# Layer 0 edge attributes: contiguous load into a two-slot staging buffer, then a ScalarE copy into the edge ring, with the semaphores reworked to match

A Trainium2 kernel in raw Bass, reviewed for correctness before it was run.

## The reference

~~~python
import numpy as np
import jax
import jax.numpy as jnp
def _softmax(x, axis=-1):
    return jax.nn.softmax(x, axis=axis)
def _gelu(x):
    return jax.nn.gelu(x, approximate=True)
def _silu(x):
    return jax.nn.silu(x)
def _sigmoid(x):
    return jax.nn.sigmoid(x)
def _layernorm(x, axis=-1, eps=1e-05):
    m = jnp.mean(x, axis=axis, keepdims=True)
    v = jnp.var(x, axis=axis, keepdims=True)
    return (x - m) / jnp.sqrt(v + eps)
def _scatter_add(tgt, idx, src, axis=0):
    return tgt.at[idx].add(src)
def _segment_sum(src, seg, n):
    return jax.ops.segment_sum(src, seg, n)
kernel_name = 'mk_gnn_resnorm_d2_gnn_r8_4248de'
def setup_inputs(seed: int=0):
    np.random.seed(seed)
    _w = jnp.asarray
    def _rec_inputs():
        import jax
        import jax.numpy as jnp
        _gk = jax.random.key(seed)
        x = -0.0001006 + 1 * jax.random.normal(jax.random.fold_in(_gk, 1), (12500, 48), jnp.float32)
        src = jax.random.randint(jax.random.fold_in(_gk, 2), (200000,), 0, 12500, jnp.int32)
        dst = jax.random.randint(jax.random.fold_in(_gk, 3), (200000,), 0, 12500, jnp.int32)
        _o = jnp.argsort(dst, stable=True)
        src = src[_o]
        dst = dst[_o]
        edge_attr_32 = 0.000189758 + 1.00013 * jax.random.normal(jax.random.fold_in(_gk, 12), (200000, 32), jnp.float32)
        edge_attr_48 = -4.21973e-05 + 0.999841 * jax.random.normal(jax.random.fold_in(_gk, 13), (200000, 48), jnp.float32)
        return (x, src, dst, edge_attr_32, edge_attr_48)
    x, src, dst, edge_attr_32, edge_attr_48 = _rec_inputs()
    def _L0_gnn_setup():
        import jax, jax.numpy as jnp
        import numpy as np
        N_NODES = 12500
        key = jax.random.key(seed)
        k1, k2, k3, k4, k5, k6 = jax.random.split(key, 6)
        node_dim, edge_dim, hidden = (48, 32, 128)
        E = 200000
        x = jax.random.normal(k1, (N_NODES, node_dim), dtype=jnp.float32)
        edge_index = jax.random.randint(k2, (2, E), 0, N_NODES, dtype=jnp.int64)
        edge_attr = jax.random.normal(k3, (E, edge_dim), dtype=jnp.float32)
        in_dim = 2 * node_dim + edge_dim
        s1 = 1.0 / np.sqrt(in_dim)
        s2 = 1.0 / np.sqrt(hidden)
        W1 = jax.random.uniform(k4, (in_dim, hidden), minval=-s1, maxval=s1, dtype=jnp.float32)
        b1 = jax.random.uniform(k5, (hidden,), minval=-s1, maxval=s1, dtype=jnp.float32)
        W2 = jax.random.uniform(k6, (hidden, node_dim), minval=-s2, maxval=s2, dtype=jnp.float32)
        b2 = jnp.zeros((node_dim,), dtype=jnp.float32)
        return {'x': x, 'edge_index': edge_index, 'edge_attr': edge_attr, 'W1': W1, 'b1': b1, 'W2': W2, 'b2': b2}
    _L0_gnn_all = _L0_gnn_setup()
    _L0_gnn_in = {k: v for k, v in _L0_gnn_all.items() if k in ('W1', 'b1', 'W2', 'b2')}
    del _L0_gnn_all
    def _L1_gnn_setup():
        import jax, jax.numpy as jnp
        import numpy as np
        N_NODES = 12500
        N_EDGES = 200000
        D_FEAT = 48
        key = jax.random.key(seed)
        k1, k2, k3, k4 = jax.random.split(key, 4)
        node_feat = jax.random.normal(k1, (N_NODES, D_FEAT), dtype=jnp.float32)
        edge_feat = jax.random.normal(k2, (N_EDGES, D_FEAT), dtype=jnp.float32)
        src = jax.random.randint(k3, (N_EDGES,), 0, N_NODES, dtype=jnp.int32)
        dst = jax.random.randint(k4, (N_EDGES,), 0, N_NODES, dtype=jnp.int32)
        eps = jnp.zeros((1,), dtype=jnp.float32)
        return {'node_feat': node_feat, 'edge_feat': edge_feat, 'src': src, 'dst': dst, 'eps': eps}
    _L1_gnn_all = _L1_gnn_setup()
    _L1_gnn_in = {k: v for k, v in _L1_gnn_all.items() if k in ('eps',)}
    del _L1_gnn_all
    return {'x': x, 'src': src, 'dst': dst, 'edge_attr_32': edge_attr_32, 'edge_attr_48': edge_attr_48, 'L0_gnn_W1': _L0_gnn_in['W1'], 'L0_gnn_b1': _L0_gnn_in['b1'], 'L0_gnn_W2': _L0_gnn_in['W2'], 'L0_gnn_b2': _L0_gnn_in['b2'], 'L1_gnn_eps': _L1_gnn_in['eps']}
def reference(x, src, dst, edge_attr_32, edge_attr_48, L0_gnn_W1, L0_gnn_b1, L0_gnn_W2, L0_gnn_b2, L1_gnn_eps):
    import jax
    import jax.numpy as jnp
    def _L0_gnn_ref(x, edge_index, edge_attr, W1, b1, W2, b2):
        import jax, jax.numpy as jnp
        import numpy as np
        N_NODES = 12500
        src, dst = (edge_index[0], edge_index[1])
        x_i = x[dst]
        x_j = x[src]
        tmp = jnp.concatenate([x_i, x_j, edge_attr], axis=1)
        h = jax.nn.relu(tmp @ W1 + b1)
        msg = h @ W2 + b2
        out = jax.ops.segment_sum(msg, dst, num_segments=N_NODES)
        return out
    def _L1_gnn_ref(node_feat, edge_feat, src, dst, eps):
        import jax, jax.numpy as jnp
        import numpy as np
        N_NODES = 12500
        N_EDGES = 200000
        D_FEAT = 48
        m = jax.nn.relu(node_feat[src] + edge_feat)
        neigh = jax.ops.segment_sum(m, dst, num_segments=N_NODES)
        return (1.0 + eps[0]) * node_feat + neigh
    edge_index = jnp.stack([src, dst])
    x = _layernorm(x + _L0_gnn_ref(x, edge_index, edge_attr_32, L0_gnn_W1, L0_gnn_b1, L0_gnn_W2, L0_gnn_b2), axis=-1)
    x = _layernorm(x + _L1_gnn_ref(x, edge_attr_48, src, dst, L1_gnn_eps), axis=-1)
    return x
_drawn_inputs = setup_inputs
def setup_inputs(seed=0):
    import zlib
    import numpy as np
    out = dict(_drawn_inputs(seed))
    spreads = {'L0_gnn_b2': (0.0, 0.1)}
    factors = {}
    for name, (base, spread) in spreads.items():
        noise = np.random.default_rng([zlib.crc32(name.encode()), seed]).standard_normal(out[name].shape)
        drawn = base * np.exp(spread * noise) if base else spread * noise
        out[name] = jnp.asarray(drawn.astype(out[name].dtype))
    for name, factor in factors.items():
        out[name] = (out[name] * factor).astype(out[name].dtype)
    return out
~~~

## The kernel before

This version passed the check below.

Parts that the change does not touch are left out, as marked.

~~~python
import math
from contextlib import ExitStack
import concourse.bass as bass
from concourse import mybir
F32 = mybir.dt.float32
F32R = mybir.dt.float32r
I32 = mybir.dt.int32
U32 = mybir.dt.uint32
ALU = mybir.AluOpType
ACT = mybir.ActivationFunctionType
AX = mybir.AxisListType
N = 12500
D = 48
DE = 32
H = 128
E = 200000
P = 128
TILES = 4
GE = P * TILES
UNROLL = 4
WIN = 48
GROUPS = -(-E // GE)
ITERS = -(-GROUPS // UNROLL)
LAST = GROUPS - 1 - (ITERS - 1) * UNROLL
SLOTS = ITERS * UNROLL
EPAD = SLOTS * GE
HALVES = SLOTS // 2
CHUNKS = 10
CN = N // CHUNKS
CB = 10
NP = CN // CB
PAIRS = SLOTS // 2
PARTS = 2
RING = 8
TALL = P // 2
SUMS = 2 * D + 1
MSGW = 100
HB = CB // 2
PIECES = 2 * CHUNKS
EARLY = CHUNKS - 1
NORM_ITER = ITERS - 1 - 2 * EARLY
ACCW = P * ITERS
XROWS = N + 1
TROWS = -(-(XROWS + P) // P) * P
NORM_EPS = 1e-5
PLACED = 3
BANKS = 4
SPLIT_X = 8
FIRST_PICK, LAST_PICK = SPLIT_X + PIECES // 4 + 1, 2 * ITERS - 3
SPLIT_X1 = LAST_PICK
LAST_HALVES = ((EARLY - 1, 1), (EARLY, 1))
ROUND = 1.5 * 2 ** 23
FIRST = 4
LISTED, SPLITS = 3, 4
SRC_AT = PIECES * HB * D - SLOTS * TILES
# ... lines 56 to 70 left out
def thirds_of(products):
    n = len(products)
    return [n * k // 3 - 1 for k in (1, 2, 3)] if n >= 3 else []
def plan_pairs(first, last):
    picks, units = [], {}
    for s in range(first, last, 4):
# ... lines 77 to 84 left out
AHEAD = 2
PLAN0, PRODUCTS0 = plan_pairs(FIRST_PICK, LAST_PICK)
PICK0_OF = {group: q for q, (group, _, _) in enumerate(PLAN0)}
PLAN, PRODUCTS = plan([(s, 10 if s < 0 else 8 if s < UNROLL * NORM_ITER else 7) for s in range(-AHEAD, GROUPS)], GROUPS - 1)
PICK_OF = {group: q for q, (group, _, _) in enumerate(PLAN)}
THIRDS0 = {u[k] for u in PRODUCTS0.values() for k in thirds_of(u)}
THIRDS = {u[k] for s, u in PRODUCTS.items() if s >= 0 for k in thirds_of(u)}
# ... lines 92 to 95 left out
def build(nc, x, xT, src_tiles, dst_tiles, dst_groups, e32, e48, w1, w2, b1, b2, eps, ident, iota, center, normed,
          src_rows, src_columns, places, earlier, spare, out):
    ctx = ExitStack()
    with ctx:
        def sb(name, shape, dt=F32):
            return ctx.enter_context(nc.sbuf_tensor(name, shape, dt))
        def pb(name, shape, dt=F32):
            return ctx.enter_context(nc.psum_tensor(name, shape, dt))
        def sem(name):
            return ctx.enter_context(nc.semaphore(name))
        def sems(name, n):
            return [sem(f"{name}{k}") for k in range(n)]
        rows_dram = nc.dram_tensor("rows_dram", (SLOTS, P), F32, kind="Internal").ap()
        x1_dram = nc.dram_tensor("x1_dram", (N, D), F32, kind="Internal").ap()
        table = [nc.dram_tensor(f"table{n}_dram", (TROWS, D), F32, kind="Internal").ap() for n in range(2)]
# ... lines 111 to 123 left out
        low = sb("low", [ITERS, UNROLL])
        high = sb("high", [ITERS, UNROLL])
        base = sb("base", [ITERS, UNROLL])
        wide = sb("wide", [ITERS, UNROLL])
        normed_sb = sb("normed_sb", [ITERS, 1])
        late = sb("late", [ITERS, UNROLL])
        base_row = sb("base_row", [1, SLOTS], I32)
        n_wide = sb("n_wide", [1, 1])
        n_wide_i = sb("n_wide_i", [1, 1], I32)
        rel = sb("rel", [P, SLOTS, TILES])
        dst_t = rel[:, :, :].rearrange("p g t -> p (g t)").bitcast(I32)
        idx = sb("idx", [P, 2, TILES], U32)
        edge = sb("edge", [P, RING, TILES, P])
        hot = sb("hot", [P, UNROLL, TILES, WIN], F32R)
        x_win = sb("x_win", [P, UNROLL, TALL])
        w_edge = sb("w_edge", [P, UNROLL, H])
        edgeT = sb("edgeT", [P, UNROLL, GE])
        hT = sb("hT", [H, 2, GE])
        by_slot = edgeT[:, :, :].rearrange("p u e -> p (u e)")
        e48_sb = by_slot[:, GE:GE + UNROLL * TILES * D].rearrange("p (u t f) -> p u t f", u=UNROLL, t=TILES)
        pre1 = by_slot[:, GE + UNROLL * TILES * D:GE + 2 * UNROLL * TILES * D].rearrange("p (u t f) -> p u t f", u=UNROLL, t=TILES)
        msg = sb("msg", [P, UNROLL, TILES, MSGW], F32R)
        places_sb = sb("places_sb", [NP, CHUNKS])
        at_place = sb("at_place", [NP, PLACED, CHUNKS, P], F32R)
        place_row = sb("place_row", [NP, PLACED, P])
        col_place = sb("col_place", [P, SLOTS])
        spread = col_place[0:ITERS, :].rearrange("p (q c) -> p q c", c=UNROLL)
        col_rest = sb("col_rest", [P, SLOTS])
        picked = sb("picked", [P, D, CB])
        x1_parts = sb("x1_parts", [NP, CHUNKS, PARTS, CB * D], F32R)
        acc = sb("acc", [P, ACCW])
        zero_table = acc[:, 0:TROWS // P * D]
        staged_sb = sb("staged_sb", [P, CN])
        staged = staged_sb[0:SUMS, :]
        feats = sb("feats", [NP, PIECES, HB * D])
        resid_sb = sb("resid_sb", [P, PIECES * HB * D])
        resid = resid_sb[0:NP, :].rearrange("p (c n) -> p c n", c=PIECES)
# ... lines 161 to 206 left out
        s_general = sem("s_general")
        s_passed = sem("s_passed")
        s_xT = sem("s_xT")
        s_x = sem("s_x")
        s_x1 = sem("s_x1")
        s_out = sem("s_out")
        s_iota = sem("s_iota")
        s_first_src = sem("s_first_src")
        s_src = sem("s_src")
        s_listed = sem("s_listed")
        s_rows_x = sem("s_rows_x")
        s_turned = sem("s_turned")
        s_rows = sem("s_rows")
        s_rows_dram = sem("s_rows_dram")
        s_rel = sem("s_rel")
        s_dst_again = sem("s_dst_again")
        N_CONST = 17
        def layer_sems(n):
            per_slot = {"edges": 2 if n else RING // 2, "rows": RING, "row": PLACED, **({} if n else {"window": UNROLL})}
            counts = ("onehot", "awin", "stat", "trans", "edgeT", "pre", "h", "msgp", "sum", "high", "msg", "seg", "acc",
                      "parts", "zeroed", "places", "third", "ten", "picked", "staged", "nodes",
                      "resid", "square", "var", "std", "rstd", "norm")
            return {**{w: sems(f"s{n}_{w}", k) for w, k in per_slot.items()}, **{w: sem(f"s{n}_{w}") for w in counts}}
        def general_sems(n):
            counts = ("zeroed", "table", "idx", "edges", "dst", "rows", "trans", "edgeT", "pre", "h", "msgp", "sum",
                      "msg", "row", "same", "merged", "addend", "added", "step")
            return {w: sem(f"g{n}_{w}") for w in counts}
        S0, S1 = layer_sems(0), layer_sems(1)
        G0, G1 = general_sems(0), general_sems(1)
        block = ctx.enter_context(nc.Block())
        def wait_group(eng, s, i, u, back=0):
            if UNROLL * i + u - back < 0:
                return
            eng.wait_ge(s, i * UNROLL + (u - back + 1))
        def wait_count(eng, s, h, per, n):
            if isinstance(h, int) and per * h + n <= 0:
                return
            eng.wait_ge(s, h * per + n)
# ... lines 245 to 301 left out
        def nodes_in_psum(piece):
            bank = ps_early if piece in LAST_HALVES else ps_nodes
            return bank[0:NP, 0:HB * D].unsqueeze(1)
        def chunks_of(nodes):
            return nodes.rearrange("p (c h) n -> p c (h n)", h=2)
        def by_chunk(sums):
            return sums[:, 0:N].rearrange("d (c n) -> d c n", c=CHUNKS)
        def by_node(dram):
            return dram.rearrange("(c p k) f -> p c (k f)", c=CHUNKS, p=NP)
        def store_chunk(sp, n, c):
            S, dram, nodes, done = ((S0, x1_dram, feats, s_x1), (S1, out, resid, s_out))[n]
            sp.wait_ge(S["norm"], number((c, 1), 1))
            sp.dma_start(by_node(dram)[:, bass.ds(c, 1)], chunks_of(nodes)[:, bass.ds(c, 1)]).then_inc(done, 16)
        @block.sync
        def _(sp):
            def load_e32(done, half, slot):
                sp.dma_start(edge[:, slot:slot + 2, :, 2 * D:P].rearrange("p g t f -> p (g t) f"),
                             e32[bass.ds(half, 1), :, :].rearrange("a p (t f) -> (a p) t f", f=DE)).then_inc(done, 16)
            def load_e48(done, half, slot):
                sp.dma_start(e48_sb[:, slot:slot + 2, :, :].rearrange("p g t f -> p (g t f)"),
                             e48[bass.ds(half, 1), :, :].rearrange("a p n -> (a p) n")).then_inc(done, 16)
            first = FIRST * UNROLL * TILES
            sp.dma_start(src_all[:, 0:first], src_tiles[:, 0:first]).then_inc(s_first_src, 16)
            sp.dma_start(dst_g, dst_groups).then_inc(s_dst_g, 16)
            sp.dma_start(dst_t, dst_tiles).then_inc(s_dst_t, 16)
            held = []
            def load_row(S, q, group):
                if q >= PLACED:
                    sp.wait_ge(S["places"], q - PLACED + 1)
                sp.dma_start(place_row[:, q % PLACED, :], rows_dram[group:group + 1, :].to_broadcast([NP, P])).then_inc(S["row"][q % PLACED], 16)
            def load_rows(steps):
                for q, (group, find, _) in enumerate(PLAN):
                    if find in steps:
                        load_row(S1, q, group)
            starts = []
            def loads0(p):
                i = p // 2
                if p % 2 == 0:
                    starts[:] = first_nodes(sp, held, "first", i)
                if p == 2 * LISTED + 6:
                    sp.wait_ge(s_rows, 1)
                    sp.dma_start(rows_dram.rearrange("(k p) e -> p k e", k=SPLITS), rows_sb.rearrange("p (k e) -> p k e", k=SPLITS)
                                 ).then_inc(s_rows_dram, 16)
                    sp.wait_ge(s_rows_dram, 16)
                for q, (group, find, _) in enumerate(PLAN0):
                    if find == p:
                        load_row(S0, q, group)
                wait_for(sp, S0["trans"], 2 * p - RING + 1)
                load_e32(S0["edges"][p % (RING // 2)], p, 2 * p % RING)
                wait_for(sp, S0["awin"], p - 2)
                for g in pair(p):
                    sp.dma_start(x_win[0:D, g % UNROLL, 0:WIN], xT[:, bass.ds(starts[g % UNROLL], WIN)]).then_inc(S0["window"][g % UNROLL], 16)
                if p in (4, 6):
                    for k in range(CHUNKS // 2 * (p // 2 - 2), CHUNKS // 2 * (p // 2 - 1)):
                        sp.dma_start(chunks_of(feats)[:, k:k + 1], by_node(x[0:N, :])[:, k:k + 1]).then_inc(s_rows_x, 16)
                stored = i - NORM_ITER - 6
                if p % 2 == 1 and stored >= 0 and stored % 2 == 0:
                    store_chunk(sp, 0, stored // 2)
            def loads1(i, c):
                if first_iteration(i):
                    sp.wait_ge(S0["pre"], GROUPS)
                for h in range(2):
                    wait_group(sp, S1["sum"], i, 2 * h + 1, back=UNROLL)
                    load_e48(S1["edges"][h], i * 2 + h, 2 * h)
                    if not first_iteration(i):
                        load_rows(range(i * UNROLL + 2 * h - 2, i * UNROLL + 2 * h))
                if first_iteration(i):
# ... lines 369 to 377 left out
            def windowed():
# ... lines 379 to 381 left out
                for c in range(CHUNKS):
                    sp.dma_start(by_chunk(acc[0:D, :])[:, bass.ds(c, 1), :], by_chunk(xT)[:, bass.ds(c, 1), :]).then_inc(s_xT, 16)
                first = FIRST * UNROLL * TILES
                sp.dma_start(src_all[:, first:], src_tiles[:, first:]).then_inc(s_src, 16)
                for p in range(3, HALVES):
                    loads0(p)
# ... lines 388 to 395 left out
            def general_layer(G, n):
                def loads(h):
                    wait_count(sp, G["added"], h, 32 * TILES, 0)
                    sp.dma_start(idx[:, 0:2, :].rearrange("p g t -> p (g t)"),
                                 src_tiles[:, bass.ds(h * 2 * TILES, 2 * TILES)]).then_inc(G["idx"], 16)
                    (load_e48 if n else load_e32)(G["edges"], h, 0)
                sp.wait_ge(G["zeroed"], 1)
# ... lines 403 to 407 left out
            def general():
                for u in range(UNROLL):
                    sp.wait_ge(S0["rows"][u], 16 * TILES)
                sp.dma_start(chunks_of(feats), by_node(x[0:N, :])).then_inc(s_x, 16)
                sp.wait_ge(s_rel, 1)
# ... lines 413 to 423 left out
        def _(pool):
            def gather(cols, rows_of, index, done):
                pool.indirect_dma_start(out=cols, out_offset=None, in_=rows_of,
                                        in_offset=bass.IndirectOffsetOnAxis(ap=index, axis=0)).then_inc(done, 16)
            def src_of(i, u, t):
                return src_all[:, (i * UNROLL + u) * TILES + t:(i * UNROLL + u) * TILES + t + 1]
            def thirds_before(products, step):
                return sum(len(thirds_of(u)) for s, u in products.items() if 0 <= s < step)
            def in_step(g, k):
                p = g // 2 - 2
                if k == 0:
                    wait_for(pool, S0["awin"], p)
                elif k == 1:
                    wait_for(pool, S0["msgp"], 2 * p - 4)
                elif k < 4:
                    wait_for(pool, S0["pre"], 2 * p - 4 + k)
                elif k < 7 and p >= 0 and thirds_of(PRODUCTS0.get(p, ())):
                    pool.wait_ge(S0["third"], thirds_before(PRODUCTS0, p) + k - 3)
# ... lines 442 to 445 left out
            def gathers(S, rows_of, read, i):
                for u in groups_of(i):
                    g = i * UNROLL + u
                    wait_for(pool, S[read], g - RING)
                    for t in range(gathered(S, g)):
                        if S is S0:
# ... lines 452 to 485 left out
            def general():
                for u in range(UNROLL):
                    pool.wait_ge(S0["rows"][u], 16 * TILES)
                general_layer(G0, 0)
                pool.wait_ge(s_x1, 16 * CHUNKS)
# ... lines 491 to 493 left out
        def _(act):
            act.dma_start(ident_sb[:, :], ident).then_inc(s_ident, 16)
            act.dma_start(normed_sb[:, :], normed).then_inc(s_normed, 16)
            for dst, src in ((iota_sb[:, :], iota), (w2_sb[:, :], w2), (b1_sb[:, :], b1),
                             (places_sb[:, :], places), (b2_sb[:, :], b2.to_broadcast([P, D])), (res_scale[:, :], eps.to_broadcast([P, 1])),
                             *((c[k * D:(k + 1) * D, :], center) for c in (center0, center1) for k in range(2)), (w_full[:, :], w1), (earlier_sb[:, :], earlier),
                             (spare_sb[:, :], spare)):
                act.dma_start(dst, src).then_inc(s_const, 16)
            for u in range(UNROLL):
                act.dma_start(w_edge[D:P, u, :], w1[D:P, :]).then_inc(s_const, 16)
            act.wait_ge(s_const, 16 * N_CONST)
            def squares(S, slot, centred):
                nc.scalar.activation(square[:, slot:slot + 1, :], centred, ACT.Square).then_inc(S["square"], 1)
            def deviations(S, c):
                act.wait_ge(S["var"], number(c, 1))
                nc.scalar.activation(one(std, c), one(var, c), ACT.Sqrt, bias=norm_eps[0:NP, :], scale=1.0 / D).then_inc(S["std"], 1)
            def squares_of_sums(n, S, c):
                act.wait_ge(S["resid" if n else "nodes"], number(c, 1))
                squares(S, c[1], one(resid, c) if n else nodes_in_psum(c))
            def stage(S, i, c):
                act.wait_ge(S["acc"], i * UNROLL)
                nc.scalar.activation(staged[:, :].unsqueeze(1), by_chunk(acc[0:SUMS, :])[:, bass.ds(c, 1), :], ACT.Copy).then_inc(S["staged"], 1)
            def steps0(p):
                for g in pair(p):
                    wait_for(act, S0["trans"], g)
                    nc.scalar.activation(edgeT[:, g % UNROLL, :], ps_t[g % 2][:, :], ACT.Copy).then_inc(S0["edgeT"], 1)
                for g in pair(p - 2):
                    wait_for(act, S0["msgp"], pair(p - 2)[-1])
                    wait_for(act, S0["seg"], g - UNROLL)
                    nc.scalar.activation(msg[:, g % UNROLL, :, 0:D], ps_m[:, g % 2, :, :], ACT.Copy).then_inc(S0["high"], 1)
                if piece_at(p, 5) is not None:
                    deviations(S0, piece_at(p, 5))
                for g in pair(p - 1):
                    wait_for(act, S0["pre"], g)
                    nc.scalar.activation(hT[:, g % 2, :], ps_h[g % 2][:, :], ACT.Relu, bias=b1_sb[:, :]).then_inc(S0["h"], 1)
                c = piece_at(p, 3)
                if c is not None and c[1] == 0:
                    stage(S0, (p - 3) // 2, c[0])
                if piece_at(p, 4) is not None:
                    squares_of_sums(0, S0, piece_at(p, 4))
                if p == 2 * LISTED + 3:
                    act.wait_ge(s_turned, 1)
                    nc.scalar.activation(rows_sb, ps_rows, ACT.Copy).then_inc(s_rows, 1)
            def steps1(i, u, c, before):
                if before is not None and u == 1:
                    squares_of_sums(1, S1, before)
                if is_group(i, u):
                    wait_group(act, S1["sum"], i, u)
                    nc.scalar.activation(msg[:, u, :, 0:D], pre1[:, u, :, :], ACT.Relu).then_inc(S1["high"], 1)
                if c is not None and c[1] == 0 and u == 2:
                    stage(S1, i, c[0])
                if before is not None and u == 2:
                    deviations(S1, before)
            def windowed():
                for n, S in ((0, S0), (1, S1)):
                    if n == 0:
                        layer_by_pairs(steps0)
                        act.wait_ge(S0["msg"], GROUPS)
                        nc.scalar.activation(ps_iota, iota_sb[:, :], ACT.Copy).then_inc(s_iota, 1)
                    else:
                        layer(steps1, 0)
                    for h in range(2):
                        squares_of_sums(n, S, (EARLY, h))
                    for h in range(2):
                        deviations(S, (EARLY, h))
            def norm(S):
                for m in range(PIECES + 1):
                    if m < PIECES:
                        if m >= 2:
                            act.wait_ge(S["var"], m - 1)
                        act.wait_ge(S["resid"], m + 1)
                        squares(S, m % 2, one(resid, divmod(m, 2)))
                    if m >= 1:
                        deviations(S, divmod(m - 1, 2))
            def general_steps0(h):
                for u in range(2):
                    wait_count(act, G0["trans"], h, 2, u + 1)
                    nc.scalar.activation(edgeT[:, 0, :], ps_t[0][:, :], ACT.Copy).then_inc(G0["edgeT"], 1)
                    wait_count(act, G0["pre"], h, 2, u + 1)
                    nc.scalar.activation(hT[:, 0, :], ps_h[0][:, :], ACT.Relu, bias=b1_sb[:, :]).then_inc(G0["h"], 1)
            def general_steps1(h):
                for u in range(2):
                    wait_count(act, G1["sum"], h, 2, u + 1)
                    nc.scalar.activation(pre1[:, 1, :, :], pre1[:, 0, :, :], ACT.Relu).then_inc(G1["msg"], 1)
            def general():
                peeled(act, general_steps0, HALVES)
                norm(S0)
                peeled(act, general_steps1, HALVES)
                norm(S1)
            act.wait_ge(s_set, 1)
            nc.scalar.activation(root_eps[:, :], norm_eps[:, :], ACT.Sqrt).then_inc(s_table, 1)
            act.wait_ge(s_table, 1)
            by_width(act, general, windowed)
        @block.tensor
        def _(pe):
# ... lines 589 to 596 left out
            def sum_messages(S, g):
                if S is S1 and g % 2 == 0:
                    wait_for(pe, S["acc"], g - 1)
                wait_for(pe, S["msg"], g)
                for t in range(TILES):
                    last = nc.tensor.matmul(ps_s[g % 2], lhsT=msg[:, g % UNROLL, t, 0:SUMS], rhs=hot[:, g % UNROLL, t, :],
                                            start=(t == 0), stop=(t == TILES - 1))
                last.then_inc(S["seg"], 1)
            def output_layer(g):
                wait_for(pe, S0["h"], g)
                for t in range(TILES):
                    last = nc.tensor.matmul(ps_m[:, g % 2, t, :], lhsT=hT[:, g % 2, t * P:(t + 1) * P], rhs=w2_sb[:, :],
                                            start=True, stop=True)
                last.then_inc(S0["msgp"], 1)
            def turn_places():
                n = SLOTS // SPLITS
                pe.wait_ge(s_listed, 1)
                for k in range(SPLITS):
                    last = nc.tensor.transpose(ps_rows[:, k * P:(k + 1) * P], col_place[:, k * n:(k + 1) * n], ident_sb[:, :])
                last.then_inc(s_turned, 1)
            def transposes(g):
                pe.wait_ge(S0["rows"][g % RING], landed(S0, g))
                for t in range(TILES):
                    if t == 1:
                        pe.wait_ge(S0["window"][g % UNROLL], 16 * (g // UNROLL) + 16)
                    last = nc.tensor.transpose(ps_t[g % 2][:, t * P:(t + 1) * P], edge[:, g % RING, t, :], ident_sb[:, :])
                last.then_inc(S0["trans"], 1)
            def edges_there(p):
                pe.wait_ge(S0["edges"][p % (RING // 2)], 16 * (p // (RING // 2)) + 16)
            def steps0(p):
                if pair(p):
                    if p < 3:
                        edges_there(p)
                    if not PRODUCTS0.get(p - 1):
                        wait_for(pe, S0["onehot"], pair(p)[-1])
                    wait_for(pe, S0["edgeT"], 2 * p - 1)
                    for g in pair(p):
                        transposes(g)
                    wait_for(pe, *((S0["stat"], 2 * p - 1) if p < 4 else (S0["acc"], 2 * p - 7)))
                    first = 2 * p % UNROLL
                    nc.tensor.matmul(ps_as[:, 0:H], lhsT=x_win[:, first:first + 2, :].rearrange("d g n -> d (g n)"), rhs=w_full[:, :],
                                     start=True, stop=True).then_inc(S0["awin"], 1)
                else:
                    wait_for(pe, S0["acc"], 2 * p - 7)
                for g in pair(p - 3):
                    sum_messages(S0, g)
                for g in pair(p - 2):
# ... lines 644 to 646 left out
                for g in pair(p - 1):
                    wait_for(pe, S0["edgeT"], g)
                    if p < 4:
                        wait_for(pe, S0["stat"], g)
                    nc.tensor.matmul(ps_h[g % 2][:, :], lhsT=w_edge[:, g % UNROLL, :], rhs=edgeT[:, g % UNROLL, :],
                                     start=True, stop=True).then_inc(S0["pre"], 1)
                if p == FIRST_PICK:
                    pe.wait_ge(S0["parts"], PARTS * PIECES)
                products = PRODUCTS0.get(p, ())
                pick_rows(S0, products[:-1], [ps_early])
                if products:
                    wait_for(pe, S0["onehot"], pair(p + 1)[-1])
                pick_rows(S0, products[-1:], [ps_early])
                if p == 2 * LISTED + 2:
# ... lines 661 to 698 left out
            def last_to_nodes(S):
                pe.wait_ge(S["acc"], GROUPS)
                for h in range(2):
                    pe.wait_ge(S["resid" if S is S1 else "norm"], 2 * EARLY - 1 + h)
                    to_nodes(S, acc[0:SUMS, EARLY * CN:N], (EARLY, h))
            def windowed():
# ... lines 705 to 711 left out
            def merge_tiles(G, h, u):
                for t in range(TILES):
                    n = u * TILES + t
                    wait_count(pe, G["dst"], h, 2, u + 1)
                    wait_count(pe, G["same"], h, 2 * TILES, n)
                    nc.tensor.transpose(ps_row, dst_f[:, t:t + 1].to_broadcast([P, P]), ident_sb[:, :]).then_inc(G["row"], 1)
                    wait_count(pe, G["addend"], h, 2 * TILES, n)
                    wait_count(pe, G["msg"], h, 2, u + 1)
                    wait_count(pe, G["same"], h, 2 * TILES, n + 1)
                    nc.tensor.matmul(ps_merged, lhsT=same[:, :], rhs=pre1[:, 1, t, :], start=True, stop=True).then_inc(G["merged"], 1)
            def general_steps0(h):
                for u in range(2):
                    pe.wait_ge(G0["edges"], h * 16 + 16)
                    wait_count(pe, G0["rows"], h, 64 * TILES, (u + 1) * 32 * TILES)
                    for t in range(TILES):
                        last = nc.tensor.transpose(ps_t[0][:, t * P:(t + 1) * P], edge[:, u, t, :], ident_sb[:, :])
                    last.then_inc(G0["trans"], 1)
                    wait_count(pe, G0["edgeT"], h, 2, u + 1)
                    nc.tensor.matmul(ps_h[0][:, :], lhsT=w_full[:, :], rhs=edgeT[:, 0, :], start=True, stop=True).then_inc(G0["pre"], 1)
                    wait_count(pe, G0["h"], h, 2, u + 1)
                    for t in range(TILES):
                        last = nc.tensor.matmul(ps_m[:, 0, t, :], lhsT=hT[:, 0, t * P:(t + 1) * P], rhs=w2_sb[:, :], start=True, stop=True)
                    last.then_inc(G0["msgp"], 1)
                    merge_tiles(G0, h, u)
            def general_steps1(h):
# ... lines 737 to 744 left out
        def _(dve):
# ... lines 746 to 771 left out
            link(nc.vector.tensor_tensor(high[:, :], high[:, :], base[:, :], ALU.subtract))
            nc.vector.scalar_tensor_tensor(wide[:, :], high[:, :], float(WIN), late[:, :], ALU.is_ge, ALU.max).then_inc(s_wide, 1)
            dve.wait_ge(s_windows, 1)
            nc.vector.tensor_copy(base_row[:, :], ps_t[0][0:1, 0:SLOTS]).then_inc(s_known, 1)
# ... lines 776 to 787 left out
            def list_places(step):
# ... lines 789 to 798 left out
                else:
                    nc.vector.tensor_tensor(col_rest[:, :], col_rest[:, :], src_col, ALU.add).then_inc(s_listed, 1)
            def onehots(g, rows, numbers):
                return nc.vector.tensor_tensor(rows, numbers.unsqueeze(1).to_broadcast([P, TILES, WIN]),
                                               rel[:, g:g + 1, :].rearrange("p g t -> p (g t)").unsqueeze(2)
                                               .to_broadcast([P, TILES, WIN]), ALU.is_equal)
            starts, held = [], []
            def accumulate(S, g):
# ... lines 807 to 809 left out
                if S is S1 or g % 2 == 1:
                    wait_for(dve, S["acc"], g - 1)
                if S is S1 and g % 2 == 0:
                    wait_for(dve, S["seg"], min(g + 1, GROUPS - 1))
                nc.vector.tensor_tensor(acc[0:SUMS, bass.ds(first, WIN)], acc[0:SUMS, bass.ds(first, WIN)], ps_s[g % 2], ALU.add).then_inc(S["acc"], 1)
            def low_part(S, g):
                slot = g % UNROLL
                high = msg[:, slot, :, 0:D].bitcast(F32)
                if S is S0:
                    nc.vector.tensor_tensor(msg[:, slot, :, D:2 * D], ps_m[:, g % 2, :, :], high, ALU.subtract).then_inc(S["msg"], 1)
                else:
                    nc.vector.scalar_tensor_tensor(msg[:, slot, :, D:2 * D], pre1[:, slot, :, :], 0.0, high, ALU.max, ALU.subtract).then_inc(S["msg"], 1)
            def offset_messages(p):
                for g in pair(p):
                    onehots(g, hot[:, g % UNROLL, :, :], iota_sb[:, :])
                if pair(p):
                    wait_for(dve, S0["high"], pair(p)[-1])
                for q, (_, find, _) in enumerate(PLAN0):
                    if find == p + 2:
# ... lines 829 to 831 left out
            def place_windows(p):
                if not pair(p - 3):
                    wait_for(dve, S0["awin"], p)
                for g in pair(p):
                    nc.vector.tensor_copy(w_edge[0:WIN, g % UNROLL, :], ps_a[g % 2]).then_inc(S0["stat"], 1)
            def zero_sums(read, c, pieces=1):
                dve.wait_ge(read, c * pieces + pieces)
                nc.vector.tensor_copy(by_chunk(acc[0:SUMS, :])[:, bass.ds(c, 1), :], zeros[0:SUMS, :].unsqueeze(1).to_broadcast([SUMS, 1, CN])).then_inc(S0["zeroed"], 1)
            def steps0(p):
                for q, (_, _, select) in enumerate(PLAN0):
# ... lines 842 to 845 left out
                if pair(p - 3):
                    wait_for(dve, S0["seg"], pair(p - 3)[-1])
                if pair(p):
                    place_windows(p)
# ... lines 850 to 854 left out
                for g in pair(p + 1):
                    onehots(g, edge[:, g % RING, :, 0:WIN], iota_sb[:, :]).then_inc(S0["onehot"], 1)
                if p == 0:
                    nc.vector.memset(acc[0:SUMS, 0:N], 0.0).then_inc(s_set, 1)
                if piece_at(p, 6) is not None:
                    divide(S0, piece_at(p, 6), in_psum(piece_at(p, 6)), feats)
# ... lines 861 to 873 left out
            def find_places(S, q):
                dve.wait_ge(S["row"][q % PLACED], 16 * turns(q))
                nc.vector.tensor_tensor(at_place[:, q % PLACED, :, :], place_row[:, q % PLACED, :].unsqueeze(1).to_broadcast([NP, CHUNKS, P]),
                                        ps_places.unsqueeze(2).to_broadcast([NP, CHUNKS, P]), ALU.is_equal).then_inc(S["places"], 1)
            def select_rows(S, picks, q, banks):
# ... lines 879 to 886 left out
                dve.wait_ge(S["picked"], 2 * q + 1)
                nc.vector.tensor_reduce(edge[:, group % RING, TILES - 1, D:2 * D], picked[:, :, :], AX.X, ALU.add).then_inc(S["picked"], 1)
            def picks_of_step(step):
                for q, (_, _, select) in enumerate(PLAN):
# ... lines 891 to 895 left out
            def steps1(i, u, c, before):
                if is_group(i, u):
                    if i * UNROLL + u in PICK_OF:
                        dve.wait_ge(S1["picked"], 2 * PICK_OF[i * UNROLL + u] + 2)
                    if u % 2 == 0:
                        dve.wait_ge(S1["edges"][u // 2], i * 16 + 16)
                    g = i * UNROLL + u
                    dve.wait_ge(S1["rows"][g % RING], landed(S1, g))
                    nc.vector.tensor_tensor(pre1[:, u, :, :], edge[:, g % RING, :, D:2 * D], e48_sb[:, u, :, :], ALU.add).then_inc(S1["sum"], 1)
                if is_group(i, u + 1):
                    onehots(g + 1, hot[:, (u + 1) % UNROLL, :, :], ps_iota)
# ... lines 907 to 910 left out
                if is_group(i, u):
                    wait_for(dve, S1["high"], g)
                    low_part(S1, g)
                picks_of_step(i * UNROLL + u)
# ... lines 915 to 950 left out
            def windowed():
                for g in pair(0):
                    onehots(g, edge[:, g % RING, :, 0:WIN], iota_sb[:, :]).then_inc(S0["onehot"], 1)
                layer_by_pairs(steps0)
                dve.wait_ge(s_iota, 1)
# ... lines 956 to 975 left out
            def general_layer(G, S, n, link):
                per_half = [0]
                def steps(h):
# ... lines 979 to 983 left out
                    for u in range(2):
# ... lines 985 to 988 left out
                        if n == 0:
                            wait_count(dve, G["msgp"], h, 2, u + 1)
                            nc.vector.tensor_tensor(pre1[:, 1, :, :], ps_m[:, 0, :, :], b2_sb[:, :].unsqueeze(1).to_broadcast([P, TILES, D]),
                                                    ALU.add).then_inc(G["msg"], 1)
                        else:
                            dve.wait_ge(G["edges"], h * 16 + 16)
                            wait_count(dve, G["rows"], h, 32 * TILES, (u + 1) * 16 * TILES)
                            nc.vector.tensor_tensor(pre1[:, 0, :, :], edge[:, u, :, D:2 * D], e48_sb[:, u, :, :], ALU.add).then_inc(G["sum"], 1)
                        for t in range(TILES):
                            m = u * TILES + t
                            wait_count(dve, G["dst"], h, 2, u + 1)
                            wait_count(dve, G["row"], h, 2 * TILES, m + 1)
                            nc.vector.tensor_scalar(same[:, :], ps_row, dst_f[:, t:t + 1], None, ALU.is_equal).then_inc(G["same"], 1)
                            wait_count(dve, G["same"], h, 2 * TILES, m + 1)
# ... lines 1003 to 1039 left out
def kernel(**inputs):
# ... lines 1041 to 1044 left out
    e32, e48 = np.asarray(inputs["edge_attr_32"]), np.asarray(inputs["edge_attr_48"])
    def padded_rows(a, rows, fill):
        out = np.full((rows,) + a.shape[1:], fill, a.dtype)
        out[:a.shape[0]] = a
# ... lines 1049 to 1057 left out
    arrays = {
# ... lines 1059 to 1071 left out
        "iota": np.tile(np.arange(WIN, dtype=np.float32), (P, 1)),
# ... lines 1073 to 1081 left out
    args = [nc.dram_tensor(k, a.shape, mybir.dt.from_np(a.dtype), kind="ExternalInput").ap() for k, a in arrays.items()]
    out = nc.dram_tensor("out", (N, D), F32, kind="ExternalOutput").ap()
# ... lines 1084 to 1086 left out
~~~

## The change

The 32-wide edge attributes of layer 0 used to be written by DMA straight into columns 96 to 127 of the `edge` ring, in short 128-byte runs. Now each half is loaded as one contiguous 1 KiB row per partition into `e32_sb`, which has two slots. ScalarE copies it into the ring two pair-steps ahead of the transposes and counts the copies on `copied`. SyncE waits on that count before it refills a slot, and TensorE waits on it before it transposes.

~~~diff
--- before.py
+++ after.py
@@ -138,8 +138,9 @@
         x_win = sb("x_win", [P, UNROLL, TALL])
         w_edge = sb("w_edge", [P, UNROLL, H])
         edgeT = sb("edgeT", [P, UNROLL, GE])
         hT = sb("hT", [H, 2, GE])
+        e32_sb = sb("e32_sb", [P, 2, 2 * TILES * DE])
         by_slot = edgeT[:, :, :].rearrange("p u e -> p (u e)")
         e48_sb = by_slot[:, GE:GE + UNROLL * TILES * D].rearrange("p (u t f) -> p u t f", u=UNROLL, t=TILES)
         pre1 = by_slot[:, GE + UNROLL * TILES * D:GE + 2 * UNROLL * TILES * D].rearrange("p (u t f) -> p u t f", u=UNROLL, t=TILES)
         msg = sb("msg", [P, UNROLL, TILES, MSGW], F32R)
@@ -221,10 +222,10 @@
         s_rel = sem("s_rel")
         s_dst_again = sem("s_dst_again")
         N_CONST = 17
         def layer_sems(n):
-            per_slot = {"edges": 2 if n else RING // 2, "rows": RING, "row": PLACED, **({} if n else {"window": UNROLL})}
-            counts = ("onehot", "awin", "stat", "trans", "edgeT", "pre", "h", "msgp", "sum", "high", "msg", "seg", "acc",
+            per_slot = {"edges": 2, "rows": RING, "row": PLACED, **({} if n else {"window": UNROLL})}
+            counts = ("onehot", "copied", "awin", "stat", "trans", "edgeT", "pre", "h", "msgp", "sum", "high", "msg", "seg", "acc",
                       "parts", "zeroed", "places", "third", "ten", "picked", "staged", "nodes",
                       "resid", "square", "var", "std", "rstd", "norm")
             return {**{w: sems(f"s{n}_{w}", k) for w, k in per_slot.items()}, **{w: sem(f"s{n}_{w}") for w in counts}}
         def general_sems(n):
@@ -316,8 +317,10 @@
         def _(sp):
             def load_e32(done, half, slot):
                 sp.dma_start(edge[:, slot:slot + 2, :, 2 * D:P].rearrange("p g t f -> p (g t) f"),
                              e32[bass.ds(half, 1), :, :].rearrange("a p (t f) -> (a p) t f", f=DE)).then_inc(done, 16)
+            def load_flat(half):
+                sp.dma_start(e32_sb[:, half % 2, :], e32[bass.ds(half, 1), :, :].rearrange("a p n -> (a p) n")).then_inc(S0["edges"][half % 2], 16)
             def load_e48(done, half, slot):
                 sp.dma_start(e48_sb[:, slot:slot + 2, :, :].rearrange("p g t f -> p (g t f)"),
                              e48[bass.ds(half, 1), :, :].rearrange("a p n -> (a p) n")).then_inc(done, 16)
             first = FIRST * UNROLL * TILES
@@ -345,10 +348,10 @@
                     sp.wait_ge(s_rows_dram, 16)
                 for q, (group, find, _) in enumerate(PLAN0):
                     if find == p:
                         load_row(S0, q, group)
-                wait_for(sp, S0["trans"], 2 * p - RING + 1)
-                load_e32(S0["edges"][p % (RING // 2)], p, 2 * p % RING)
+                wait_for(sp, S0["copied"], p - 2)
+                load_flat(p)
                 wait_for(sp, S0["awin"], p - 2)
                 for g in pair(p):
                     sp.dma_start(x_win[0:D, g % UNROLL, 0:WIN], xT[:, bass.ds(starts[g % UNROLL], WIN)]).then_inc(S0["window"][g % UNROLL], 16)
                 if p in (4, 6):
@@ -512,8 +515,15 @@
                 squares(S, c[1], one(resid, c) if n else nodes_in_psum(c))
             def stage(S, i, c):
                 act.wait_ge(S["acc"], i * UNROLL)
                 nc.scalar.activation(staged[:, :].unsqueeze(1), by_chunk(acc[0:SUMS, :])[:, bass.ds(c, 1), :], ACT.Copy).then_inc(S["staged"], 1)
+            def copy_edges(p):
+                if 0 <= p < HALVES:
+                    first = 2 * p % RING
+                    act.wait_ge(S0["edges"][p % 2], 16 * (p // 2) + 16)
+                    wait_for(act, S0["trans"], 2 * p - RING + 1)
+                    nc.scalar.activation(edge[:, first:first + 2, :, 2 * D:P], e32_sb[:, p % 2, :].rearrange("p (g t f) -> p g t f", g=2, t=TILES),
+                                         ACT.Copy).then_inc(S0["copied"], 1)
             def steps0(p):
                 for g in pair(p):
                     wait_for(act, S0["trans"], g)
                     nc.scalar.activation(edgeT[:, g % UNROLL, :], ps_t[g % 2][:, :], ACT.Copy).then_inc(S0["edgeT"], 1)
@@ -525,8 +535,9 @@
                     deviations(S0, piece_at(p, 5))
                 for g in pair(p - 1):
                     wait_for(act, S0["pre"], g)
                     nc.scalar.activation(hT[:, g % 2, :], ps_h[g % 2][:, :], ACT.Relu, bias=b1_sb[:, :]).then_inc(S0["h"], 1)
+                copy_edges(p + 2)
                 c = piece_at(p, 3)
                 if c is not None and c[1] == 0:
                     stage(S0, (p - 3) // 2, c[0])
                 if piece_at(p, 4) is not None:
@@ -546,8 +557,10 @@
                     deviations(S1, before)
             def windowed():
                 for n, S in ((0, S0), (1, S1)):
                     if n == 0:
+                        copy_edges(0)
+                        copy_edges(1)
                         layer_by_pairs(steps0)
                         act.wait_ge(S0["msg"], GROUPS)
                         nc.scalar.activation(ps_iota, iota_sb[:, :], ACT.Copy).then_inc(s_iota, 1)
                     else:
@@ -621,9 +634,9 @@
                         pe.wait_ge(S0["window"][g % UNROLL], 16 * (g // UNROLL) + 16)
                     last = nc.tensor.transpose(ps_t[g % 2][:, t * P:(t + 1) * P], edge[:, g % RING, t, :], ident_sb[:, :])
                 last.then_inc(S0["trans"], 1)
             def edges_there(p):
-                pe.wait_ge(S0["edges"][p % (RING // 2)], 16 * (p // (RING // 2)) + 16)
+                wait_for(pe, S0["copied"], p)
             def steps0(p):
                 if pair(p):
                     if p < 3:
                         edges_there(p)
~~~

## The check

The check is the build for the chip, then a run in the instruction-level simulator with its race detector on. The run must end, and the outputs must be finite and agree with the reference within bounds. The ways it can end:

A. it passes
B. a data race: two accesses to the same memory (SBUF, PSUM or DRAM) that nothing orders, a PSUM bank conflict among them
C. a semaphore race: a wait that different increments can meet, or an increment or clear that is not ordered with a wait and can change what the wait sees
D. deadlock or hang: instructions wait on each other for ever, whether the build finds the cycle, the simulator stops, or the run times out
E. NaN or inf turns up in an output or on the way
F. wrong values: finite, but they differ from the reference by more than the check allows
G. a read of memory that was never written or still holds another tile's data, or an access out of bounds
H. the build refuses the kernel: no space, an operand or instruction that the hardware rules do not allow, or a check of the builder such as low-precision accumulation
I. the chip stops the program with an error

## The review, before the run

Constants: GROUPS = 391, SLOTS = 392, HALVES = 196, RING = 8. `wait_for(eng, s, g)` is not shown. Its uses fit "wait for g + 1, skip when g is negative".

**`e32_sb` (SyncE DMA writes, ScalarE reads).** Load p follows `wait_for(sp, S0["copied"], p - 2)`, so the last reader of slot p % 2 has completed. Copy p waits for `16 * (p // 2) + 16` on `S0["edges"][p % 2]`. Load p + 2 is issued only after copy p, so one load per semaphore is in flight and no later increment can meet the wait. Each semaphore gets 98 loads and 98 waits. Safe.

**`edge[..., 2 * D:P]` (ScalarE writes, TensorE reads).** The old occupants of slots 2p % 8 and the next are groups 2p - 8 and 2p - 7. `wait_for(act, S0["trans"], 2 * p - RING + 1)` covers both. TensorE reads after `wait_for(pe, S0["copied"], p)`. One-hots use columns 0 to 47 and gathers 48 to 95, so bytes are disjoint. Safe.

**Trip counts.** `copy_edges(0)` and `copy_edges(1)` precede the loop, and `copy_edges(p + 2)` runs for p = 0 to 193, giving 196 copies for 196 loads. Half 195 holds one real group and one padded slot, and it was loaded whole before.

**Lost ordering on SyncE.** The dropped `trans` wait reached pair p - 4. SyncE still waits for `awin` of p - 2 before the `x_win` loads, which is later in TensorE's order. Safe.

**Deadlock.** ScalarE in step p now waits for load p + 2.
- By then it has waited for `pre` of pair p - 1. TensorE issues that after `awin` of p, so SyncE's `awin` waits are open. Copy p, which load p + 2 needs, was made in ScalarE step p - 2.
- Start: loads 0 and 1 need nothing from `copied`, and load 2 needs copy 0. Copy 2 needs only the transposes of pair 0.
- `loads0(12)` waits for `s_rows`, raised at the end of ScalarE step 9. ScalarE needs load 12 in step 10. One step of margin, correct order.
- `load_row` for pick q waits for the places of pick q - 3. A cycle would need find steps at most one apart. Picks are laid out in blocks of four steps with three slots, which makes that unlikely.
- `store_chunk(sp, 0, c)` sits at p = 171 + 4c and waits for a norm near vector step 166 + 4c. ScalarE needs the next load in step 170 + 4c. No cycle.
- TensorE's call of `edges_there` for p >= 3 is in hidden lines. Waiting for p + 1 in step p is safe, because copy p + 1 is made in ScalarE step p - 1. Waiting for p + 2 before the `pre` matmuls would hang.
- `s_set` must reach 1 before the branch for ScalarE to arrive at `copy_edges(0)`. Both branches pass that wait, so a preamble increment is implied.

**Shapes and numerics.** Output and input are both [128, 2, 4, 32], FP32, in (g, t, f) order, as in the old DMA. ScalarE Copy keeps FP32 values. Both sides are in SBUF, so no PSUM bank is added. The general path keeps `load_e32` on its own semaphore.

**Space.** The new buffer costs 2 KiB per partition. Visible tensors before it sum to about 203,100 bytes; `acc` (50,176), `x1_parts` (38,400), `feats` and `resid_sb` (19,200 each) dominate. The Trainium skill, "SBUF — State Buffer", gives about 208 KiB usable, or 212,992 bytes. About 7.8 KB then remains for hidden weights, identity, `square` and small tensors, roughly 6 KB if the names without brackets are views. The semaphore total is unchanged: two edge semaphores fewer, two `copied` more.

Least trusted: SBUF space behind the hidden allocations, then the hidden `edges_there` call.

A 81%, B 3%, C 2%, D 6%, E 0.5%, F 1%, G 1%, H 5%, I 0.5%.

Forecast: A.

## The result

The version passed the check. It also gave the right result on a Trainium2 chip.

## Which parts matter

Each of these was run through the same check:

- the change without its part at lines 320 to 350 (from `def load_e48(done, half, slot):`) of the kernel before: was refused by the build ("IndexError: list index out of range /   line 423, in _: by_width(sp, general, windowed) /   line 300, in by_width: windowed()")
- the change without its part at lines 550 to 625 (from `layer_by_pairs(steps0)`) of the kernel before: was refused by the build ("IndexError: list index out of range /   line 716, in windowed: layer_by_pairs(steps0) /   line 259, in layer_by_pairs: body(p)")

## Why

**Staging slots.** `e32_sb` has two slots. SyncE writes slot `half % 2`, and ScalarE reads slot `p % 2`. The refill is ordered by `wait_for(sp, S0["copied"], p - 2)` just before `load_flat(p)`, so the last reader of the slot has completed.

The same line keeps one load in flight per `S0["edges"]` semaphore. `16 * (p // 2) + 16` can therefore be met only by load p. Each parity has 98 loads and 98 waits, ending at 1568. Without that wait, two loads could share a semaphore and a slot could be overwritten while it is read (not run).

**Edge ring.** In the windowed branch, columns 96 to 127 now have ScalarE as writer and TensorE as reader. TensorE waits on `wait_for(pe, S0["copied"], p)`. The write back over the ring waits for `trans` of group 2p - 7, the second of pair p - 4. Inside the loop this is already met: in step p ScalarE has waited for `trans` of pair p, while copy p + 2 needs only group 2p - 3.

**Distance of two.** In ScalarE's step p, the wait for `trans` of pair p comes first and `copy_edges(p + 2)` comes later. Copy p was therefore made two steps earlier, or in the priming calls.

If the loop called `copy_edges(p)` at that place, ScalarE would wait at the top of step p for transposes of pair p. Without the priming calls, TensorE would hold them back for copy p, which comes later in ScalarE's order. Leaving out both priming calls would stop both engines in step 0 in the same way. Leaving out `copy_edges(0)` alone would not: `copied` is a count, so copy 1 would open TensorE's wait for pair 0 over ring columns that copy 0 should have filled (neither was run).

**A new start dependency.** Before, as far as the printed lines show, `awin` of step 0 needed nothing that ScalarE does after `act.wait_ge(s_set, 1)`; the constants it reads are loaded by DMAs that ScalarE issues earlier. Now TensorE's step 0 transposes need copy 0, which ScalarE makes after `act.wait_ge(s_set, 1)`. One increment of `s_set` is the `memset` in VectorE's step 0. In code order that follows `place_windows(p)`, which waits for `awin` of 0.

Had that been the only increment, TensorE, ScalarE and VectorE would have formed a cycle. If the windowed branch ran, the pass implies an earlier increment in the lines left out.

**Data.** Both sides of the copy are `[128, 2, 4, 32]` FP32, in the (g, t, f) order of the old DMA. The general layer still uses `load_e32` with its own semaphore. The build settles the 2 KiB per partition of new SBUF space.

**The runs with a part left out.** Both fail in Python while the program is being built. `edges` now has 2 entries. The old lines in `loads0` and `edges_there` index it with `p % (RING // 2)`, which reaches 2 at p = 2. These runs show that the shorter list and these two old index expressions must change together. They say nothing about whether the waits suffice. The second part also holds the priming copies, so those were not tested alone.

**Not settled.** No output shows which branch ran. 200000 edges over 12500 nodes give about 32 nodes per group of 512 edges, below `WIN = 48`, so the windowed branch is likely. `wait_for` and the later call of `edges_there` are in lines left out. No timing is shown, so any gain in speed is open.

## On a chip

The right result on a Trainium2 chip is shown, but one right run does not exclude an ordering that rarely goes wrong, and it need not have taken both branches of `by_width`. In the printed lines the order is sound. The Trainium skill page "DMA: Bandwidth & Descriptors" says that two DMAs in flight on one semaphore can open a wait early, and `wait_for(sp, S0["copied"], p - 2)` keeps each `edges` semaphore to one load.

## The review in hindsight

The forecast was right. The deciding steps were that each `edges` semaphore has one load in flight and that copy p + 2 in ScalarE's step p waits for a load that needs nothing later in ScalarE's order, as far as the printed lines show. The buffer, column and trip counts agree with the code.

Two closures were weaker than they read. On `s_set` the review wrote "Both branches pass that wait, so a preamble increment is implied". That does not follow strictly, since each branch could raise it in its own code. The review also did not say that the dependency is new: `awin` of step 0 now hangs on ScalarE, while the visible `memset` that raises `s_set` stands after VectorE's wait for `awin` of 0.

The place cycle was closed with "unlikely", not by counting the plan's steps. Space and the hidden `edges_there` call were reasonable places for least trust, and the pass settles the first.

## What to carry to other kernels

When a copy on another engine is put between a DMA and its consumer, draw the order in which each engine reaches its waits again, from the first step. The consumer now also depends on everything the copying engine waits for before its first copy. Check that refills wait for the copy and, where each wait counts one load as here, leave one DMA in flight per semaphore. When a list of semaphores is shortened, check every index into it against the new length: the two runs with a part left out failed at exactly that.
